# A change to a kernel

A Trainium2 kernel in raw Bass for eight cores. Each change is traced through the code before it is run; then its result is given, and at the end why.

## The inputs

From the reference program:

~~~python
kernel_name = 'mk_prb_d2_jaxref_r4_139f95'
~~~

The reference program's inputs, by name, type and shape, before any split over the cores:

~~~text
L0_attn_x: float32 [4, 1024, 256]
L0_attn_W_qkv: float32 [256, 768]
L0_attn_b_qkv: float32 [768]
L0_attn_W_out: float32 [256, 256]
L0_attn_b_out: float32 [256]
L0_ffn_Wq: float32 [256, 256]
L0_ffn_routers: float32 [255, 256]
L0_ffn_leaf_keys: float32 [256, 256]
L0_ffn_leaf_values: float32 [256, 256]
L0_ffn_Wout_w: float32 [256, 256]
L0_ffn_Wout_b: float32 [256]
L1_attn_W_kqv: float32 [256, 768]
L1_attn_b_kqv: float32 [768]
L1_attn_W_o: float32 [256, 256]
L1_attn_b_o: float32 [256]
L1_ffn_router_w: float32 [256, 8]
L1_ffn_gate_w: float32 [8, 256, 256]
L1_ffn_up_w: float32 [8, 256, 256]
L1_ffn_down_w: float32 [8, 256, 256]
L1_ffn_shared_gate_w: float32 [256, 512]
L1_ffn_shared_up_w: float32 [256, 512]
L1_ffn_shared_down_w: float32 [512, 256]
~~~

## The kernel

This version passes the check below. Parts that the changes do not touch are left out, as marked.

~~~python
from contextlib import ExitStack
import concourse.bass as bass
from concourse import mybir
F32 = mybir.dt.float32
BF16 = mybir.dt.bfloat16
F32R = mybir.dt.float32r
ACT = mybir.ActivationFunctionType
ALU = mybir.AluOpType
AX = mybir.AxisListType
P = 128
B, T, D = 4, 1024, 256
CORES = 8
PER_SEQ = CORES // B
TB = T // P
OWN = TB // PER_SEQ
C = OWN * P
KD = D // P
H, DK = 16, 16
NODE, DEPTH = 255, 8
E, ES = 8, 2
EA = E + ES
FF = 256
EPS = 1e-5
SCALE = 1.0 / DK ** 0.5
NEG = -1.0e30
LOWEST = -3.0e38
G4 = 4
NG = H // G4
RUNS = [(3, 0, 0), (2, 0, 1), (1, 0, 2)]
PART_AT = ((0, 1, 2), (2, 1, 0))
ROWS = sum(n for n, _, _ in RUNS) * DK
MAXR = 3
TG = 8
GT = P // TG
Q4 = 4
UT = P // Q4
CH = 2
NCH = TB // CH
CT_ = CH * P
ROWS_0 = ROWS + TG
MX0, MX = 64, GT * MAXR
ROWS_1 = ROWS + MAXR + OWN
KQ_UNITS = [(0, 0), (2, 0), (0, 1), (1, 0), (3, 0), (1, 1)]
A_UNITS = [(hh, i, part) for hh in range(G4) for i in range(OWN) for part in range((2 * (i + 1) * P + C - 1) // C)]
NU = len(A_UNITS)
NQ = 2 * EA
SHARED = 2 * ES
D_LAG = 3
WW = 3
NHS, NHR = 3, 3
GU = 3
ACC, CTX_BANK = 3, 5
OUT_BANK = 6
BANKS_ALONE, BANKS_BESIDE, BANKS_LAST, BANKS_END = (4, 5, 6, 7, 0, 1, 2, 3), (5, 6, 7), (4, 6, 7), (4,)
class Steps:
    def __init__(self, eng, sem):
        self.eng, self.sem, self.n = eng, sem, 0
    def did(self, instruction):
        instruction.then_inc(self.sem, 1)
        self.n += 1
        self.eng.wait_ge(self.sem, self.n)
def spread(main, other):
    merged, k = [], 0
    for i, item in enumerate(main):
        merged += [item] * (item is not None)
        upto = len(other) * (i + 1) // len(main)
        merged += other[k:upto]
        k = upto
    return merged
def key_tile(j):
    return 2 * (j % OWN) + j // OWN
def a_width(i, part):
    return min(C, 2 * (i + 1) * P - part * C)
def slot(i):
    order = []
    def of(kind, j, quads=False):
        if 0 <= j < TB:
            order.extend([(kind, 0, Q4 * j + b) for b in range(Q4)] if quads else [(kind, 0, j)])
# ... lines 79 to 110 left out
    order = []
# ... lines 112 to 123 left out
def keys_order():
    order = [e for u in range(len(KQ_UNITS)) for e in [("KQ", 0, u)] + [("KS", 0, u - 1)] * (u > 0)]
    order += [("V", 0, 0), ("KS", 0, len(KQ_UNITS) - 1)]
    return order + [("V", 0, j) for j in range(1, TB)]
def find_max(g):
    order, of_head = [], NU // G4
    for u in range(NU):
        hh, k = divmod(u, of_head)
        order.append(("A", g, u))
        if k == 2 and hh > 0:
            order.append(("NT", g, hh - 1))
        if k == of_head - 1:
            order.append(("N", g, hh))
    return order + [("NT", g, G4 - 1)]
LEAD = 8
OUTPUT = [[("O1", 0, 0), ("O2", 0, 0)], [], [("O3", 0, 0)], [("O4", 0, n) for n in range(OWN)]]
LOAD = (45, 45, 36, 36, 25, 25, 15, 15)
# ... lines 141 to 143 left out
    per_group, at = len(maxima) // (NG - 1), LEAD
    order, end = [("S0", 0, 0), ("S1", 0, 0)] + [("YT", 0, j) for j in range(OWN)], []
    for k, (g, t) in enumerate(steps):
        upto = min(len(maxima), LEAD + per_group * g + per_group * sum(LOAD[:t + 1]) // sum(LOAD))
        found, at = maxima[at:upto], max(at, upto)
        cut = [len(found) * m // 4 for m in range(5)]
        main = [(e, *steps[k + 1]) for e in ("S0", "S1") if k + 1 < len(steps)] + [("PV", g, t)]
        to = order if g < NG - 1 else end
# ... lines 152 to 174 left out
    rest = [e for i in range(OWN + 2, TB + 3) for event in slot(i)
            for e in [event] + [None] * (3 if i > TB and event[0] in ("ctx0", "clow0", "add0", "norm1", "turn1") else 0)]
# ... lines 177 to 183 left out
ALONE, BESIDE, LAST, END = orders()
ORDER = ALONE + BESIDE + LAST + END
LAST_READ = {"turn0": "xlow_ready", "qk0": "qk_whole", "vg0": "tanh_done", "max0": "m0_maxed", "negT0": "nr0_ready",
             "exp0": "e0_ready", "pv0": "c0_evac", "leafT0": "llow_ready", "out0": "x2_done",
             "turn1": "blow_ready1", "logits": "lg_evac", "routeT": "cmbT_ready", "KQ": "kq_evac", "V": "v_evac",
             "A": "a_maxed", "NT": "nr_ready", "YT": "y_added", "CT": "cn_done", "O1": "wolow_ready"}
PER_GROUP = {"A": NU, "NT": G4, "CT": 1}
KEPT = {("G", 0, 0): [0], ("U", 0, 0): [1], ("G", 0, 1): [2], ("D", 0, 0): range(ACC, ACC + KD), ("PV", 0, 0): [CTX_BANK],
        ("O3", 0, 0): [OUT_BANK, OUT_BANK + 1]}
def share_banks():
    bank, before, last = {}, {}, {}
    for part, ring in ((ALONE, BANKS_ALONE), (BESIDE, BANKS_BESIDE), (LAST, BANKS_LAST), (END, BANKS_END)):
        turn = 0
        for event in part:
            if event[0] in LAST_READ:
                bank[event] = ring[turn % len(ring)]
                turn += 1
                before[event] = [last[bank[event]]] if bank[event] in last else []
                last[bank[event]] = event
            elif event in KEPT:
                before[event] = [last[n] for n in KEPT[event] if n in last]
    return bank, before
BANK, BANK_BEFORE = share_banks()
def build(nc, x, rows, w_qkv, b_qkv, w_out, b_out0, wq, routersT, leafT, woutT, wout_b, w_kqv, b_kqv, b_cols, w_o,
          b_o, router_w, w_gate, w_up, w_down, out):
    ctx = ExitStack()
    with ctx:
        def sb(name, shape, dt=F32):
            return ctx.enter_context(nc.sbuf_tensor(name, shape, dt))
# ... lines 213 to 222 left out
        bcols = sb("bcols", [P, 4 * KD])
        ident = sb("ident", [P, P])
        identb = sb("identb", [P, P], BF16)
        mask_q = sb("mask_q", [P, P], BF16)
        mask_k = sb("mask_k", [P, P], BF16)
# ... lines 228 to 237 left out
        nmp = sb("nmp", [P, G4, OWN, 2])
        nm = sb("nm", [P, G4, OWN])
        nmr = sb("nmr", [P, G4, OWN])
        ns = sb("ns", [P, G4, OWN, MAXR], BF16)
        rc = sb("rc", [P, NG, OWN, G4])
        LG = sb("LG", [P, OWN, E])
        LP = sb("LP", [P, OWN, E])
        CMB = sb("CMB", [P, OWN, E])
# ... lines 246 to 249 left out
        AREA = 40224
        base = nc.sbuf_base
        arena = sb("arena", [P, AREA])
        free, pieces = [0], []
        def take(shape, dt=F32, rows=P):
            words = 1
            for n in shape:
                words *= n
            if dt == BF16:
                words //= 2
            pieces.append(nc.alloc_sbuf_tensor_at(f"piece{len(pieces)}", [rows, *shape], dt, offset=base + 4 * free[0]))
            free[0] += (words + 7) // 8 * 8
            assert free[0] <= AREA, free[0]
            return pieces[-1][(slice(None),) * (1 + len(shape))]
# ... lines 264 to 281 left out
        partsK = take([KD, 3, T], BF16)
        partsQ = take([KD, 3, C], BF16)
        KS = [take([G4, T], BF16) for _ in range(2)]
        QS = [take([G4, C], BF16) for _ in range(2)]
        vaug = take([TB, H, 32])
        XF = [take([C]) for _ in range(2)]
# ... lines 288 to 296 left out
        HS = [take([C]) for _ in range(NHS)]
        HR = [take([2, C], F32R) for _ in range(NHR)]
# ... lines 299 to 313 left out
        KS += [take([G4, T], BF16) for _ in range(2)]
        QS += [take([G4, C], BF16) for _ in range(2)]
        PT = [take([G4, C]) for _ in range(2)]
        ctxN = take([OWN, D])
        CA = take([C])
        cT = [take([2, C], F32R) for _ in range(KD)]
        YT = take([KD, C])
        assert free[0] <= end_at
        PS = ctx.enter_context(nc.psum_tensor("PS", [P, 8, C], F32))
        scr_rows = nc.dram_tensor("scr_rows", rows.shape, BF16).ap()
        scr_qk0 = nc.dram_tensor("scr_qk0", (NCH, 2, CH, Q4, 3, DK, H // KD, KD, UT), BF16).ap()
        scr_v0 = nc.dram_tensor("scr_v0", (TB, H, TG, GT, DK), F32).ap()
        scr_c0 = nc.dram_tensor("scr_c0", (TB, Q4, 2 * KD, DK // KD, H, P // Q4), F32).ap()
        scr_k = nc.dram_tensor("scr_k", (KD, 3, DK, H // KD, T), BF16).ap()
        scr_q = nc.dram_tensor("scr_q", (KD, 3, DK, H // KD, C), BF16).ap()
        scr_cmb = nc.dram_tensor("scr_cmb", (E, C), F32).ap()
        scr_own = nc.dram_tensor("scr_own", (2, TG, UT), BF16).ap()
        flat_rows, flat_in = scr_rows.rearrange("a b -> (a b)"), rows.rearrange("a b -> (a b)")
        K0 = (MAXR + TG) * P
        K1 = (MAXR + OWN) * T
        rows_k0, rows_q0 = scr_own[0], scr_own[1]
        rows_k1 = flat_rows[2 * K0:2 * K0 + K1].rearrange("(r t) -> r t", t=T)
        rows_q1 = flat_rows[2 * K0 + K1:2 * K0 + K1 + (MAXR + OWN) * C].rearrange("(r t) -> r t", t=C)
        s = {name: ctx.enter_context(nc.semaphore(name)) for name in (
            "folds_loaded bcols_loaded x_loaded others_loaded w0_loaded w_loaded rows_stored own_stored const_done pick_ready fold_done high_done low_done "
# ... lines 339 to 346 left out
            "parts_stored v_done v_evac lg_done lg_evac lshifted lprobs_ready cmb_ready cmbT_done cmbT_ready "
# ... lines 348 to 352 left out
        stack_0, stack = [s[f"stacked{j}"] for j in range(TB)], [s[f"stack{g}"] for g in range(NG)]
# ... lines 354 to 356 left out
        def bank_reads(event):
            return [(s[LAST_READ[kind]], g * PER_GROUP.get(kind, 0) + n + 1) for kind, g, n in BANK_BEFORE.get(event, ())]
        def buffer0(j):
            return 1 if j // CH == 1 else 0
        LAST_IN_PLACE = {j: max((b for b in range(j) if (buffer0(b), b % CH) == (buffer0(j), j % CH)), default=None) for j in range(TB)}
        STACK_DMAS = [2 * len(RUNS) + 2 * (LAST_IN_PLACE[j] is None) for j in range(TB)]
        def tokens(j, n=P):
            return slice(j % OWN * P, j % OWN * P + n)
        def quad_columns(stack_, rows_, u, c):
            j, b = divmod(u, Q4)
            return stack_[buffer0(j)][0:rows_, j % CH, c, :, :].rearrange("p h (t b) -> p b (h t)", b=Q4)[:, b, :]
        def key_columns(part, half_):
            return part.rearrange("p (s c t) -> p s c t", c=2, t=P)[:, :, half_, :]
        in_tiles = lambda a: a.rearrange("p (s t) -> p s t", t=P)
# ... lines 371 to 377 left out
        def _(sp):
# ... lines 379 to 381 left out
            def load_expert(e):
                if e >= 2:
                    sp.wait_ge(s["elow_done"], e - 1)
                for o, w in enumerate((w_gate, w_up, w_down)):
                    sp.dma_start(raw[e % 2][:, :, o * FF:(o + 1) * FF], wv(w[e])).then_inc(raw_loaded[e % 2], 16)
            def load_runs(dst, keys, part, sem):
                at = 0
                for n, q_part, k_part in RUNS:
                    sp.dma_start(dst[at * DK:(at + n) * DK, :, :], part(k_part if keys else q_part, n)).then_inc(sem, 16)
                    at += n
            def load_rows(j):
                for dst, src in ((QS0[buffer0(j)], rows_q0), (KS0[buffer0(j)], rows_k0)):
                    to = dst[ROWS:ROWS_0, j % CH, :, :, :].rearrange("p c h t -> p (c h) t")
                    sp.dma_start(to, src.unsqueeze(1).to_broadcast([TG, Q4 * H, UT])).then_inc(stack_0[j], 16)
# ... lines 396 to 407 left out
            for kind, g, n in ORDER:
# ... lines 409 to 447 left out
                elif kind == "routeT":
                    sp.wait_ge(s["cmbT_ready"], 1)
                    sp.dma_start(scr_cmb, cT8).then_inc(s["cmb_stored"], 16)
                elif kind == "KS" and n % 3 == 2:
                    m = n // 3
                    sp.wait_ge(s["parts_ready"], n + 1)
                    sp.dma_start(scr_k[m].rearrange("a d h t -> (d h) a t"), partsK[:, m, :, :]).then_inc(s["parts_stored"], 16)
                    sp.dma_start(scr_q[m].rearrange("a d h t -> (d h) a t"), partsQ[:, m, :, :]).then_inc(s["parts_stored"], 16)
                elif kind == "KS" and n in (3, 4) or kind == "YE":
                    for g_ in {3: (0,), 4: (1,), 0: (2, 3)}[n]:
                        sp.wait_ge(s["parts_stored"], 32 * (1 if g_ < 2 else 2))
                        if g_ == 0:
                            sp.wait_ge(s["rows_stored"], 16)
                        if g_ >= 2:
                            sp.wait_ge(s["y_done"], NQ)
                        h0 = g_ % 2 * G4
                        for dst, scr, side in ((KS[g_], scr_k, 1), (QS[g_], scr_q, 0)):
                            part = lambda p, k: scr[g_ // 2, p:p + k, :, h0:h0 + G4, :].rearrange("a d h t -> (a d) h t")
                            load_runs(dst, side == 1, part, stack[g_])
                        for dst, src, w in ((KS[g_], rows_k1, T), (QS[g_], rows_q1, C)):
                            sp.dma_start(dst[ROWS:ROWS_1, :, :], src.unsqueeze(1).to_broadcast([MAXR + OWN, G4, w])).then_inc(stack[g_], 16)
# ... lines 469 to 473 left out
        def _(pool):
            G = nc.gpsimd
            step = Steps(pool, s["p_step"])
            for side in range(2):
                own = flat_in[side * K0 + MAXR * P:(side + 1) * K0].rearrange("(r t g) -> r t g", t=TG, g=GT)
                G.dma_start(scr_own[side].rearrange("r (t b) -> r t b", b=Q4), own[:, :, 0:Q4]).then_inc(s["own_stored"], 16)
            G.dma_start(scr_rows, rows).then_inc(s["rows_stored"], 16)
            G.memset(one[:, :], 1.0)
            step.did(G.memset(half[:, :], -0.5))
            def power(at, n, count):
                pool.wait_ge(s["var_ready"], count)
                G.tensor_tensor(rstd[:, at:at + n], var[:, at:at + n], half[:, 0:n], ALU.pow).then_inc(s["rstd_ready"], 1)
            step.did(G.memset(ident[:, :], 0.0))
            step.did(G.affine_select(out=ident[:, :], in_=ident[:, :], compare_op=ALU.not_equal, fill=1.0,
                                     base=0, pattern=[[-1, P]], channel_multiplier=1))
            G.tensor_scalar(ones_r[:, :], ident[0:2, :], 0.0, 1.0, ALU.mult, ALU.add).then_inc(s["consts_ready"], 1)
            power(0, OWN, 1)
            pool.wait_ge(s["blow_ready"], 1)
            G.dma_start(bias_r[1:2, :], blow.bitcast(F32)).then_inc(s["bias_ready"], 16)
            for i in range(2):
                G.memset(V0[i][:, :, DK:32], 1.0).then_inc(s["ones_ready"], 1)
            step.did(G.memset(mask_q[:, :], 0.0))
            step.did(G.memset(mask_k[:, :], 0.0))
            step.did(G.affine_select(out=mask_q[:, :], in_=mask_q[:, :], compare_op=ALU.is_ge, fill=NEG,
                                     base=0, pattern=[[-1, P]], channel_multiplier=1))
            step.did(G.affine_select(out=mask_k[:, :], in_=mask_k[:, :], compare_op=ALU.is_ge, fill=NEG,
                                     base=0, pattern=[[1, P]], channel_multiplier=-1))
            G.tensor_scalar(identb[:, :], ident[:, :], 1.0, None, ALU.mult).then_inc(s["const_done"], 1)
            pool.wait_ge(s["const_done"], 1)
            step.did(G.memset(pick, 1.0))
            step.did(G.affine_select(out=pick, in_=pick, compare_op=ALU.is_ge, fill=0.0,
                                     base=0, pattern=[[-MAXR, GT], [0, P]], channel_multiplier=1))
            G.affine_select(out=pick, in_=pick, compare_op=ALU.is_ge, fill=0.0,
                            base=MAXR - 1, pattern=[[MAXR, GT], [0, P]], channel_multiplier=-1).then_inc(s["pick_ready"], 1)
            pool.wait_ge(s["pick_ready"], 1)
            def grow_tree(j):
# ... lines 510 to 524 left out
            for kind, g, n in ORDER:
# ... lines 526 to 535 left out
                elif kind == "M":
# ... lines 537 to 540 left out
                    else:
                        r = n // 2 - ES
                        if n % 2 == 0:
                            pool.wait_ge(cb_loaded[r % 2], 16 * (r // 2 + 1))
                        G.tensor_tensor(h, h, cb[r % 2], ALU.mult).then_inc(s["hf_ready"], 1)
                elif kind == "X":
                    pool.wait_ge(s["hhigh_ready"], n + 1)
                    pool.wait_ge(s["hf_ready"], n + 1)
                    G.tensor_tensor(HR[n % NHR][:, 1, :], HS[n % NHS], HR[n % NHR][:, 0, :].bitcast(F32),
                                    ALU.subtract).then_inc(s["hlow_ready"], 1)
                elif kind == "KQ" and n == 0:
                    pool.wait_ge(s["x2_done"], TB)
                    G.memset(vaug[:, :, :, DK:32], 1.0).then_inc(s["aug_ready"], 1)
        @block.vector
        def _(dve):
            V = nc.vector
            step = Steps(dve, s["d_step"])
            def low(to, whole, high):
                return V.tensor_tensor(to, whole, high.bitcast(F32), ALU.subtract)
            def variances(tile0, at, n):
                for j in range(n):
                    i = V.bn_stats(st[:, at + j, :], xs[:, tile0 + j, :])
                step.did(i)
                for j in range(n):
                    i = V.bn_aggr(mv[:, at + j, :], st[:, at + j, :])
                step.did(i)
                V.tensor_scalar(var[:, at:at + n], mv[:, at:at + n, 1], EPS, None, ALU.add).then_inc(s["var_ready"], 1)
# ... lines 568 to 573 left out
            def normed(to, j, at):
                return V.tensor_scalar(to, xs[:, j, :], mv[:, at:at + 1, 0], rstd[:, at:at + 1], ALU.subtract, ALU.mult)
            def negated_parts(nm_, rest, to):
                step.did(V.tensor_scalar(to[0], nm_, -1.0, None, ALU.mult))
                step.did(V.scalar_tensor_tensor(rest, nm_, -1.0, to[0], ALU.mult, ALU.subtract))
                step.did(V.tensor_copy(to[1], rest))
                return V.tensor_tensor(to[2], rest, to[1], ALU.subtract)
# ... lines 581 to 596 left out
                V.tensor_tensor(CMB[:, :, :], LP[:, :, :], CMB[:, :, :], ALU.subtract).then_inc(s["cmb_ready"], 1)
            for kind, g, n in ORDER:
# ... lines 599 to 688 left out
                elif kind == "YT":
                    dve.wait_ge(s["yT_done"], n + 1)
                    V.tensor_tensor(xs[:, n, :], PS[:, BANK[event], 0:D], xs[:, n, :], ALU.add).then_inc(s["y_added"], 1)
                elif kind == "KS":
                    blk, half_ = KQ_UNITS[n]
                    if blk < KD:
                        to = [key_columns(partsK[:, blk, PART_AT[1][p], :], half_) for p in range(3)]
                        whole = in_tiles(XF[n % 2])
                    else:
                        to = [partsQ[:, blk - KD, p, :] for p in range(3)]
                        whole = XF[n % 2]
                    dve.wait_ge(s["kq_evac"], n + 1)
                    step.did(V.tensor_tensor(whole, whole, to[0], ALU.subtract))
                    step.did(V.tensor_copy(to[1], whole))
                    V.tensor_tensor(to[2], whole, to[1], ALU.subtract).then_inc(s["parts_ready"], 1)
                elif kind == "A":
                    hh, i, part = A_UNITS[n]
                    dve.wait_ge(s["a_scored"], g * NU + n + 1)
                    V.tensor_reduce(nmp[:, hh, i, part:part + 1], PS[:, BANK[event], 0:a_width(i, part)], AX.X,
                                    ALU.max).then_inc(s["a_maxed"], 1)
                elif kind == "N":
                    dve.wait_ge(s["a_maxed"], g * NU + (n + 1) * (NU // G4))
                    if g > 0:
                        dve.wait_ge(s["nsT_done"], (g - 1) * G4 + n + 1)
                    step.did(V.tensor_reduce(nm[:, n, :], nmp[:, n, :, :], AX.X, ALU.max))
                    negated_parts(nm[:, n, :], nmr[:, n, :], [ns[:, n, :, p] for p in range(MAXR)]).then_inc(s["ns_ready"], 1)
# ... lines 715 to 734 left out
        def _(act):
            A = nc.scalar
            def spread_weights(r):
                src = scr_cmb[r:r + 1, :].partition_broadcast(P).rearrange("p o t -> p (o t)")
                act.dma_start(cb[r % 2], src).then_inc(cb_loaded[r % 2], 16)
            act.wait_ge(s["w0_loaded"], 16)
            A.copy(w0_r[:, 0, :, 0:2 * D], w0_s[:, :, 0:2 * D]).then_inc(s["high_done"], 1)
            for kind, g, n in ORDER:
# ... lines 743 to 852 left out
                elif kind == "YE":
                    act.wait_ge(s["y_done"], NQ)
                    A.copy(YT, PS[:, ACC:ACC + KD, :]).then_inc(s["y_evac"], 1)
                elif kind == "KQ":
                    blk, half_ = KQ_UNITS[n]
# ... lines 858 to 860 left out
                    if n >= 2:
                        act.wait_ge(s["parts_ready"], n - 1)
                    bias = bcols[:, 2 * KD + blk:2 * KD + blk + 1]
                    A.activation(XF[n % 2], PS[:, BANK[event], :], ACT.Identity, bias=bias)
                    if blk < KD:
                        to, whole = key_columns(partsK[:, blk, PART_AT[1][0], :], half_), in_tiles(PS[:, BANK[event], :])
                    else:
                        to, whole = partsQ[:, blk - KD, 0, :], PS[:, BANK[event], :]
                    A.activation(to, whole, ACT.Identity, bias=bias).then_inc(s["kq_evac"], 1)
                elif kind == "V":
                    act.wait_ge(s["v_done"], n + 1)
                    act.wait_ge(s["aug_ready"], 1)
                    A.copy(vaug[:, key_tile(n), :, 0:DK],
                           PS[:, BANK[event], 0:D].rearrange("p (h d) -> p h d", d=DK)).then_inc(s["v_evac"], 1)
                elif kind == "NT":
                    act.wait_ge(s["nsT_done"], g * G4 + n + 1)
                    A.copy(QS[g][ROWS:ROWS + MAXR, n, :], PS[ROWS:ROWS + MAXR, BANK[event], :]).then_inc(s["nr_ready"], 1)
# ... lines 878 to 893 left out
        def _(pe):
            M = nc.tensor
            def three(to, left, right, start, stop=True, blocks=range(KD)):
                passes = [(k, a, z) for k in blocks for a, z in ((0, 0), (0, 1), (1, 0))]
                for n, (k, a, z) in enumerate(passes):
                    last = M.matmul(to, left(a, k), right(z, k), start=start and n == 0, stop=stop and n + 1 == len(passes))
                return last
            def bias(to, at, n):
                M.matmul(to, ones_r[:, 0:P], bias_r[:, at:at + n], start=True, stop=False)
            pe.wait_ge(s["consts_ready"], 1)
            for kind, g, n in ORDER:
# ... lines 905 to 907 left out
                if kind == "weights0" and n == 2:
                    pe.wait_ge(s["folds_loaded"], 64)
                    for bank, left, right in ((0, wq_s, rT_s), (2, lT_s, wwT_s)):
                        for m in range(KD):
# ... lines 912 to 1029 left out
                elif kind == "V":
                    pe.wait_ge(s["blow_ready1"], n + 1)
                    to = PS[:, BANK[event], 0:D]
                    bias(to, BV, D)
                    three(to, lambda a, k: xb[:, n // OWN, a, k, tokens(n)],
                          lambda z, k: w1_r[:, z, k, 2 * D:3 * D], False).then_inc(s["v_done"], 1)
                elif kind == "A":
                    hh, i, part = A_UNITS[n]
                    w = a_width(i, part)
                    if n == 0:
                        pe.wait_ge(stack[g], 16 * (2 * len(RUNS) + 2))
                        pe.wait_ge(s["const_done"], 1)
                    own = 2 * i * P - part * C
                    masked = 0 <= own < w
                    last = M.matmul(PS[:, BANK[event], 0:w], QS[g][0:ROWS_1, hh, i * P:(i + 1) * P],
                                    KS[g][0:ROWS_1, hh, part * C:part * C + w], start=True, stop=not masked)
                    if masked:
                        last = M.matmul(PS[:, BANK[event], own:own + P], identb[:, :], mask_q[:, :], start=False, stop=True)
                    last.then_inc(s["a_scored"], 1)
                elif kind == "NT":
                    pe.wait_ge(s["ns_ready"], g * G4 + n + 1)
                    for j in range(OWN):
                        last = M.matmul(PS[ROWS:ROWS + MAXR, BANK[event], j * P:(j + 1) * P], ns[:, n, j, :], identb[:, :],
                                        start=True, stop=True)
                    last.then_inc(s["nsT_done"], 1)
                elif kind in ("S0", "S1"):
                    p, q0 = int(kind[1]), n // 2 * P
                    if n == 0:
                        pe.wait_ge(s["nr_ready"], g * G4 + 2 * p + 2)
                        if g == 0 and p == 0:
                            pe.wait_ge(s["hs_ready"], NQ)
                            pe.wait_ge(s["y_evac"], 1)
                    if 2 * (g * TB + n) + p >= 2:
                        pe.wait_ge(s["p_ready"], 2 * (g * TB + n) + p - 1)
                    own = n % 2 == 0
                    for hh in (2 * p, 2 * p + 1):
                        last = M.matmul(PS[:, hh, 0:C - q0], KS[g][0:ROWS_1, hh, n * P:(n + 1) * P], QS[g][0:ROWS_1, hh, q0:C],
                                        start=True, stop=not own)
                        if own:
                            last = M.matmul(PS[:, hh, 0:P], identb[:, :], mask_k[:, :], start=False, stop=True)
                    last.then_inc(s["s_scored"], 1)
                elif kind == "PV":
                    q0 = n // 2 * P
                    pe.wait_ge(s["p_ready"], 2 * (g * TB + n) + 2)
                    if n == 0:
                        pe.wait_ge(s["v_evac"], TB)
                        if g > 0:
                            pe.wait_ge(s["c_evac"], g)
# ... lines 1078 to 1101 left out
def kernel(**inputs):
# ... lines 1103 to 1129 left out
    of_pair = mark(np.arange(OWN)[:, None] == pairs)
# ... lines 1131 to 1135 left out
        rows = np.concatenate([r.ravel() for r in (
            np.ones((MAXR, P), np.float32), own_token,
            np.zeros((MAXR, P), np.float32), np.where(own_token > 0, np.float32(0), np.float32(NEG)),
            np.ones((MAXR, T), np.float32), other_tile,
            np.zeros((MAXR, C), np.float32), np.where((of_pair > 0) & (h == 0), np.float32(NEG), np.float32(0)))])
        laid.append({k: np.ascontiguousarray(v) for k, v in {"x": mine, "rows": rows.reshape(P, -1), **same}.items()})
    nc = bacc.Bacc("TRN2", target_bir_lowering=False, num_devices=CORES)
    aps = [nc.dram_tensor(f"in_{k}", v.shape, mybir.dt.from_np(v.dtype), kind="ExternalInput").ap() for k, v in laid[0].items()]
    out = nc.dram_tensor("out_0", (C, D), F32, kind="ExternalOutput").ap()
    build(nc, *aps, out)
    r = run_bass_kernel_spmd(nc, [{f"in_{k}": v for k, v in m.items()} for m in laid], core_ids=list(range(CORES)))
    whole = np.empty((B, OWN, PER_SEQ, P, D), np.float32)
# ... lines 1148 to 1152 left out
~~~

## The check

Each version is built for the chip and then run in the instruction-level simulator with its race detector on. The run must end, and the outputs must be finite and agree with the reference within bounds. A version can fail by a data race, a semaphore race, a deadlock, NaN or inf, wrong values, a read of memory that it has not written, or a refusal by the build. The simulator fills memory that was never written with NaN and refuses most reads of bytes that still belong to an earlier tile.

## Change 1, to the kernel above

~~~diff
--- before.py
+++ after.py
@@ -39,9 +39,13 @@
 CT_ = CH * P
 ROWS_0 = ROWS + TG
 MX0, MX = 64, GT * MAXR
-ROWS_1 = ROWS + MAXR + OWN
+HALF = P // 2
+ADDED = MAXR + OWN
+RUNS_Q, RUNS_K = ((0, 2), (2, 1)), ((0, 1), (1, 2))
+ROWS_1 = ADDED + 3 * DK
+PAIRS = G4 // 2
 KQ_UNITS = [(0, 0), (2, 0), (0, 1), (1, 0), (3, 0), (1, 1)]
-A_UNITS = [(hh, i, part) for hh in range(G4) for i in range(OWN) for part in range((2 * (i + 1) * P + C - 1) // C)]
+A_UNITS = [(p, s, i, part) for p in range(PAIRS) for i in range(OWN) for part in range((2 * (i + 1) * P + C - 1) // C) for s in range(2)]
 NU = len(A_UNITS)
 NQ = 2 * EA
 SHARED = 2 * ES
@@ -126,15 +130,15 @@
     order += [("V", 0, 0), ("KS", 0, len(KQ_UNITS) - 1)]
     return order + [("V", 0, j) for j in range(1, TB)]
 def find_max(g):
-    order, of_head = [], NU // G4
+    order, of_pair = [], NU // PAIRS
     for u in range(NU):
-        hh, k = divmod(u, of_head)
+        p, k = divmod(u, of_pair)
         order.append(("A", g, u))
-        if k == 2 and hh > 0:
-            order.append(("NT", g, hh - 1))
-        if k == of_head - 1:
-            order.append(("N", g, hh))
-    return order + [("NT", g, G4 - 1)]
+        if k == 3 and p > 0:
+            order.append(("NT", g, p - 1))
+        if k == of_pair - 1:
+            order.append(("N", g, p))
+    return order + [("NT", g, PAIRS - 1)]
 LEAD = 8
 OUTPUT = [[("O1", 0, 0), ("O2", 0, 0)], [], [("O3", 0, 0)], [("O4", 0, n) for n in range(OWN)]]
 LOAD = (45, 45, 36, 36, 25, 25, 15, 15)
@@ -185,9 +189,9 @@
 ORDER = ALONE + BESIDE + LAST + END
 LAST_READ = {"turn0": "xlow_ready", "qk0": "qk_whole", "vg0": "tanh_done", "max0": "m0_maxed", "negT0": "nr0_ready",
              "exp0": "e0_ready", "pv0": "c0_evac", "leafT0": "llow_ready", "out0": "x2_done",
-             "turn1": "blow_ready1", "logits": "lg_evac", "routeT": "cmbT_ready", "KQ": "kq_evac", "V": "v_evac",
+             "turn1": "blow_ready1", "logits": "lg_evac", "routeT": "cmbT_ready", "KQ": "parts_ready", "V": "v_evac",
              "A": "a_maxed", "NT": "nr_ready", "YT": "y_added", "CT": "cn_done", "O1": "wolow_ready"}
-PER_GROUP = {"A": NU, "NT": G4, "CT": 1}
+PER_GROUP = {"A": NU, "NT": PAIRS, "CT": 1}
 KEPT = {("G", 0, 0): [0], ("U", 0, 0): [1], ("G", 0, 1): [2], ("D", 0, 0): range(ACC, ACC + KD), ("PV", 0, 0): [CTX_BANK],
         ("O3", 0, 0): [OUT_BANK, OUT_BANK + 1]}
 def share_banks():
@@ -223,8 +227,9 @@
         bcols = sb("bcols", [P, 4 * KD])
         ident = sb("ident", [P, P])
         identb = sb("identb", [P, P], BF16)
-        mask_q = sb("mask_q", [P, P], BF16)
-        mask_k = sb("mask_k", [P, P], BF16)
+        ident2 = sb("ident2", [P, 2, P], BF16)
+        mask_q = sb("mask_q", [P, 2, P], BF16)
+        mask_k = sb("mask_k", [P, 2, P], BF16)
         one = sb("one", [P, 1])
         half = sb("half", [P, OWN])
         st = sb("st", [P, 2 * TB, 6])
@@ -279,12 +284,11 @@
         xn = [take([D]) for _ in range(2)]
         experts_at = free[0]
         free[0] = 0
-        partsK = take([KD, 3, T], BF16)
-        partsQ = take([KD, 3, C], BF16)
-        KS = [take([G4, T], BF16) for _ in range(2)]
-        QS = [take([G4, C], BF16) for _ in range(2)]
+        partsK = take([KD, 2, T], F32R)
+        partsQ = take([KD, 2, C], F32R)
+        KS = [take([PAIRS, T], F32R) for _ in range(2)]
+        QS = [take([PAIRS, C], F32R) for _ in range(2)]
         vaug = take([TB, H, 32])
-        XF = [take([C]) for _ in range(2)]
         assert free[0] <= experts_at
         free[0] = experts_at
         ww = [take([2, KD, 3 * FF], F32R) for _ in range(WW)]
@@ -311,8 +315,8 @@
         QS0.append(take([CH, Q4, H, UT], BF16))
         assert free[0] <= end_at - KD * 3 * D
         free[0] = experts_at
-        KS += [take([G4, T], BF16) for _ in range(2)]
-        QS += [take([G4, C], BF16) for _ in range(2)]
+        KS += [take([PAIRS, T], F32R) for _ in range(2)]
+        QS += [take([PAIRS, C], F32R) for _ in range(2)]
         PT = [take([G4, C]) for _ in range(2)]
         ctxN = take([OWN, D])
         CA = take([C])
@@ -320,22 +324,21 @@
         YT = take([KD, C])
         assert free[0] <= end_at
         PS = ctx.enter_context(nc.psum_tensor("PS", [P, 8, C], F32))
-        scr_rows = nc.dram_tensor("scr_rows", rows.shape, BF16).ap()
         scr_qk0 = nc.dram_tensor("scr_qk0", (NCH, 2, CH, Q4, 3, DK, H // KD, KD, UT), BF16).ap()
         scr_v0 = nc.dram_tensor("scr_v0", (TB, H, TG, GT, DK), F32).ap()
         scr_c0 = nc.dram_tensor("scr_c0", (TB, Q4, 2 * KD, DK // KD, H, P // Q4), F32).ap()
-        scr_k = nc.dram_tensor("scr_k", (KD, 3, DK, H // KD, T), BF16).ap()
-        scr_q = nc.dram_tensor("scr_q", (KD, 3, DK, H // KD, C), BF16).ap()
+        scr_k = nc.dram_tensor("scr_k", (KD, 2, DK, H // KD, T), F32).ap()
+        scr_q = nc.dram_tensor("scr_q", (KD, 2, DK, H // KD, C), F32).ap()
         scr_cmb = nc.dram_tensor("scr_cmb", (E, C), F32).ap()
         scr_own = nc.dram_tensor("scr_own", (2, TG, UT), BF16).ap()
-        flat_rows, flat_in = scr_rows.rearrange("a b -> (a b)"), rows.rearrange("a b -> (a b)")
+        flat_rows = rows.rearrange("a b -> (a b)")
         K0 = (MAXR + TG) * P
         K1 = (MAXR + OWN) * T
         rows_k0, rows_q0 = scr_own[0], scr_own[1]
         rows_k1 = flat_rows[2 * K0:2 * K0 + K1].rearrange("(r t) -> r t", t=T)
         rows_q1 = flat_rows[2 * K0 + K1:2 * K0 + K1 + (MAXR + OWN) * C].rearrange("(r t) -> r t", t=C)
         s = {name: ctx.enter_context(nc.semaphore(name)) for name in (
-            "folds_loaded bcols_loaded x_loaded others_loaded w0_loaded w_loaded rows_stored own_stored const_done pick_ready fold_done high_done low_done "
+            "folds_loaded bcols_loaded x_loaded others_loaded w0_loaded w_loaded own_stored const_done pick_ready fold_done high_done low_done "
             "rest_done brow_loaded bsum_ready blow_ready bias_ready consts_ready ones_ready raw0 raw1 ehigh_done elow_done "
             "d_step p_step "
             "var_ready rstd_ready xn_ready xT_done xhigh_ready xlow_ready qk_done qk_whole qk_evac split_ready "
@@ -367,6 +370,8 @@
             return stack_[buffer0(j)][0:rows_, j % CH, c, :, :].rearrange("p h (t b) -> p b (h t)", b=Q4)[:, b, :]
         def key_columns(part, half_):
             return part.rearrange("p (s c t) -> p s c t", c=2, t=P)[:, :, half_, :]
+        def scores(stack_, p, s_, at, n):
+            return stack_[HALF * s_:HALF * s_ + ROWS_1, p, at:at + n]
         in_tiles = lambda a: a.rearrange("p (s t) -> p s t", t=P)
         in_blocks = lambda a: a.rearrange("p (k t) -> p k t", k=KD)
         token_order = lambda a: a.rearrange("p (t c b) -> p c t b", c=Q4, b=Q4)
@@ -451,21 +456,8 @@
                 elif kind == "KS" and n % 3 == 2:
                     m = n // 3
                     sp.wait_ge(s["parts_ready"], n + 1)
-                    sp.dma_start(scr_k[m].rearrange("a d h t -> (d h) a t"), partsK[:, m, :, :]).then_inc(s["parts_stored"], 16)
-                    sp.dma_start(scr_q[m].rearrange("a d h t -> (d h) a t"), partsQ[:, m, :, :]).then_inc(s["parts_stored"], 16)
-                elif kind == "KS" and n in (3, 4) or kind == "YE":
-                    for g_ in {3: (0,), 4: (1,), 0: (2, 3)}[n]:
-                        sp.wait_ge(s["parts_stored"], 32 * (1 if g_ < 2 else 2))
-                        if g_ == 0:
-                            sp.wait_ge(s["rows_stored"], 16)
-                        if g_ >= 2:
-                            sp.wait_ge(s["y_done"], NQ)
-                        h0 = g_ % 2 * G4
-                        for dst, scr, side in ((KS[g_], scr_k, 1), (QS[g_], scr_q, 0)):
-                            part = lambda p, k: scr[g_ // 2, p:p + k, :, h0:h0 + G4, :].rearrange("a d h t -> (a d) h t")
-                            load_runs(dst, side == 1, part, stack[g_])
-                        for dst, src, w in ((KS[g_], rows_k1, T), (QS[g_], rows_q1, C)):
-                            sp.dma_start(dst[ROWS:ROWS_1, :, :], src.unsqueeze(1).to_broadcast([MAXR + OWN, G4, w])).then_inc(stack[g_], 16)
+                    for scr, parts in ((scr_k, partsK), (scr_q, partsQ)):
+                        sp.dma_start(scr[m].rearrange("a d h t -> (d h) a t"), parts[:, m, :, :].bitcast(F32)).then_inc(s["parts_stored"], 16)
                 elif kind == "O4" and n >= OWN:
                     sp.wait_ge(s["wo_added"], n + 1)
                     sp.dma_start(out.rearrange("(n p) d -> p n d", p=P)[:, n - OWN, :], xs[:, n - OWN, :]).then_inc(s["stored"], 16)
@@ -475,9 +467,8 @@
             G = nc.gpsimd
             step = Steps(pool, s["p_step"])
             for side in range(2):
-                own = flat_in[side * K0 + MAXR * P:(side + 1) * K0].rearrange("(r t g) -> r t g", t=TG, g=GT)
+                own = flat_rows[side * K0 + MAXR * P:(side + 1) * K0].rearrange("(r t g) -> r t g", t=TG, g=GT)
                 G.dma_start(scr_own[side].rearrange("r (t b) -> r t b", b=Q4), own[:, :, 0:Q4]).then_inc(s["own_stored"], 16)
-            G.dma_start(scr_rows, rows).then_inc(s["rows_stored"], 16)
             G.memset(one[:, :], 1.0)
             step.did(G.memset(half[:, :], -0.5))
             def power(at, n, count):
@@ -492,12 +483,14 @@
             G.dma_start(bias_r[1:2, :], blow.bitcast(F32)).then_inc(s["bias_ready"], 16)
             for i in range(2):
                 G.memset(V0[i][:, :, DK:32], 1.0).then_inc(s["ones_ready"], 1)
-            step.did(G.memset(mask_q[:, :], 0.0))
-            step.did(G.memset(mask_k[:, :], 0.0))
-            step.did(G.affine_select(out=mask_q[:, :], in_=mask_q[:, :], compare_op=ALU.is_ge, fill=NEG,
-                                     base=0, pattern=[[-1, P]], channel_multiplier=1))
-            step.did(G.affine_select(out=mask_k[:, :], in_=mask_k[:, :], compare_op=ALU.is_ge, fill=NEG,
-                                     base=0, pattern=[[1, P]], channel_multiplier=-1))
+            step.did(G.memset(mask_q[:, :, :], 0.0))
+            step.did(G.memset(mask_k[:, :, :], 0.0))
+            step.did(G.memset(ident2[:, :, :], 0.0))
+            for side in range(2):
+                for tile, compare, fill, sign in ((mask_q, ALU.is_ge, NEG, 1), (mask_k, ALU.is_ge, NEG, -1), (ident2, ALU.not_equal, 1.0, 1)):
+                    to = tile[HALF * side:HALF * (side + 1), :, :]
+                    step.did(G.affine_select(out=to, in_=to, compare_op=compare, fill=fill, base=0,
+                                             pattern=[[sign * HALF, 2], [-sign, P]], channel_multiplier=sign))
             G.tensor_scalar(identb[:, :], ident[:, :], 1.0, None, ALU.mult).then_inc(s["const_done"], 1)
             pool.wait_ge(s["const_done"], 1)
             step.did(G.memset(pick, 1.0))
@@ -548,6 +541,21 @@
                     pool.wait_ge(s["hf_ready"], n + 1)
                     G.tensor_tensor(HR[n % NHR][:, 1, :], HS[n % NHS], HR[n % NHR][:, 0, :].bitcast(F32),
                                     ALU.subtract).then_inc(s["hlow_ready"], 1)
+                elif kind == "V" and n in (1, 3) or kind == "YE":
+                    for g_ in {1: (0,), 3: (1,), 0: (2, 3)}[n]:
+                        pool.wait_ge(s["parts_stored"], 32 * (1 if g_ < 2 else 2))
+                        if g_ >= 2:
+                            pool.wait_ge(s["y_done"], NQ)
+                        for side in range(2):
+                            h0 = g_ % 2 * G4 + side
+                            for dst, scr, runs in ((KS[g_], scr_k, RUNS_K), (QS[g_], scr_q, RUNS_Q)):
+                                for at, n_parts in runs:
+                                    to = HALF * side + ADDED + at * DK
+                                    G.dma_start(dst[to:to + n_parts * DK, :, :],
+                                                 scr[g_ // 2, 0:n_parts, :, h0:h0 + G4 - 1:2, :].rearrange("a d p t -> (a d) p t")).then_inc(stack[g_], 16)
+                            for dst, src, w in ((KS[g_], rows_k1, T), (QS[g_], rows_q1, C)):
+                                G.dma_start(dst[HALF * side:HALF * side + ADDED, :, :],
+                                             src.unsqueeze(1).to_broadcast([ADDED, PAIRS, w])).then_inc(stack[g_], 16)
                 elif kind == "KQ" and n == 0:
                     pool.wait_ge(s["x2_done"], TB)
                     G.memset(vaug[:, :, :, DK:32], 1.0).then_inc(s["aug_ready"], 1)
@@ -691,27 +699,27 @@
                     V.tensor_tensor(xs[:, n, :], PS[:, BANK[event], 0:D], xs[:, n, :], ALU.add).then_inc(s["y_added"], 1)
                 elif kind == "KS":
                     blk, half_ = KQ_UNITS[n]
+                    bias = bcols[:, 2 * KD + blk:2 * KD + blk + 1]
+                    got = PS[:, BANK["KQ", 0, n], :]
                     if blk < KD:
-                        to = [key_columns(partsK[:, blk, PART_AT[1][p], :], half_) for p in range(3)]
-                        whole = in_tiles(XF[n % 2])
+                        high, rest = (key_columns(partsK[:, blk, p, :], half_) for p in range(2))
+                        got = in_tiles(got)
                     else:
-                        to = [partsQ[:, blk - KD, p, :] for p in range(3)]
-                        whole = XF[n % 2]
+                        high, rest = (partsQ[:, blk - KD, p, :] for p in range(2))
                     dve.wait_ge(s["kq_evac"], n + 1)
-                    step.did(V.tensor_tensor(whole, whole, to[0], ALU.subtract))
-                    step.did(V.tensor_copy(to[1], whole))
-                    V.tensor_tensor(to[2], whole, to[1], ALU.subtract).then_inc(s["parts_ready"], 1)
+                    V.scalar_tensor_tensor(rest, got, bias, high.bitcast(F32), ALU.add, ALU.subtract).then_inc(s["parts_ready"], 1)
                 elif kind == "A":
-                    hh, i, part = A_UNITS[n]
+                    p, side, i, part = A_UNITS[n]
                     dve.wait_ge(s["a_scored"], g * NU + n + 1)
-                    V.tensor_reduce(nmp[:, hh, i, part:part + 1], PS[:, BANK[event], 0:a_width(i, part)], AX.X,
+                    V.tensor_reduce(nmp[:, 2 * p + side, i, part:part + 1], PS[:, BANK[event], 0:a_width(i, part)], AX.X,
                                     ALU.max).then_inc(s["a_maxed"], 1)
                 elif kind == "N":
-                    dve.wait_ge(s["a_maxed"], g * NU + (n + 1) * (NU // G4))
+                    dve.wait_ge(s["a_maxed"], g * NU + (n + 1) * (NU // PAIRS))
                     if g > 0:
-                        dve.wait_ge(s["nsT_done"], (g - 1) * G4 + n + 1)
-                    step.did(V.tensor_reduce(nm[:, n, :], nmp[:, n, :, :], AX.X, ALU.max))
-                    negated_parts(nm[:, n, :], nmr[:, n, :], [ns[:, n, :, p] for p in range(MAXR)]).then_inc(s["ns_ready"], 1)
+                        dve.wait_ge(s["nsT_done"], (g - 1) * PAIRS + n + 1)
+                    of = slice(2 * n, 2 * n + 2)
+                    step.did(V.tensor_reduce(nm[:, of, :], nmp[:, of, :, :], AX.X, ALU.max))
+                    negated_parts(nm[:, of, :], nmr[:, of, :], [ns[:, of, :, r] for r in range(MAXR)]).then_inc(s["ns_ready"], 1)
                 elif kind == "CT":
                     dve.wait_ge(s["ctxT_done"], g + 1)
                     got = PS[:, BANK[event], :].rearrange("p (q h e) -> p q h e", q=OWN, h=G4)
@@ -858,23 +866,23 @@
                     act.wait_ge(s["kq_done"], n + 1)
                     if n == 0:
                         act.wait_ge(s["x2_done"], TB)
-                    if n >= 2:
-                        act.wait_ge(s["parts_ready"], n - 1)
-                    bias = bcols[:, 2 * KD + blk:2 * KD + blk + 1]
-                    A.activation(XF[n % 2], PS[:, BANK[event], :], ACT.Identity, bias=bias)
+                    got = PS[:, BANK[event], :]
                     if blk < KD:
-                        to, whole = key_columns(partsK[:, blk, PART_AT[1][0], :], half_), in_tiles(PS[:, BANK[event], :])
+                        to, got = key_columns(partsK[:, blk, 0, :], half_), in_tiles(got)
                     else:
-                        to, whole = partsQ[:, blk - KD, 0, :], PS[:, BANK[event], :]
-                    A.activation(to, whole, ACT.Identity, bias=bias).then_inc(s["kq_evac"], 1)
+                        to = partsQ[:, blk - KD, 0, :]
+                    A.activation(to, got, ACT.Identity, bias=bcols[:, 2 * KD + blk:2 * KD + blk + 1]).then_inc(s["kq_evac"], 1)
                 elif kind == "V":
                     act.wait_ge(s["v_done"], n + 1)
                     act.wait_ge(s["aug_ready"], 1)
                     A.copy(vaug[:, key_tile(n), :, 0:DK],
                            PS[:, BANK[event], 0:D].rearrange("p (h d) -> p h d", d=DK)).then_inc(s["v_evac"], 1)
                 elif kind == "NT":
-                    act.wait_ge(s["nsT_done"], g * G4 + n + 1)
-                    A.copy(QS[g][ROWS:ROWS + MAXR, n, :], PS[ROWS:ROWS + MAXR, BANK[event], :]).then_inc(s["nr_ready"], 1)
+                    act.wait_ge(s["nsT_done"], g * PAIRS + n + 1)
+                    for side in range(2):
+                        at = slice(HALF * side, HALF * side + MAXR)
+                        last = A.copy(QS[g][at, n, :], PS[at, BANK[event], :])
+                    last.then_inc(s["nr_ready"], 1)
                 elif kind in ("S0", "S1"):
                     p, w = int(kind[1]), C - n // 2 * P
                     if p == 0 and g * TB + n >= 2:
@@ -900,6 +908,9 @@
                 return last
             def bias(to, at, n):
                 M.matmul(to, ones_r[:, 0:P], bias_r[:, at:at + n], start=True, stop=False)
+            def masked_tile(to, side, mask, which):
+                at = slice(HALF * side, HALF * (side + 1))
+                return M.matmul(to, ident2[at, which, :], mask[at, which, :], start=False, stop=which == 1)
             pe.wait_ge(s["consts_ready"], 1)
             for kind, g, n in ORDER:
                 event = (kind, g, n)
@@ -1034,39 +1045,41 @@
                     three(to, lambda a, k: xb[:, n // OWN, a, k, tokens(n)],
                           lambda z, k: w1_r[:, z, k, 2 * D:3 * D], False).then_inc(s["v_done"], 1)
                 elif kind == "A":
-                    hh, i, part = A_UNITS[n]
+                    p, side, i, part = A_UNITS[n]
                     w = a_width(i, part)
                     if n == 0:
-                        pe.wait_ge(stack[g], 16 * (2 * len(RUNS) + 2))
+                        pe.wait_ge(stack[g], 16 * 12)
                         pe.wait_ge(s["const_done"], 1)
                     own = 2 * i * P - part * C
                     masked = 0 <= own < w
-                    last = M.matmul(PS[:, BANK[event], 0:w], QS[g][0:ROWS_1, hh, i * P:(i + 1) * P],
-                                    KS[g][0:ROWS_1, hh, part * C:part * C + w], start=True, stop=not masked)
-                    if masked:
-                        last = M.matmul(PS[:, BANK[event], own:own + P], identb[:, :], mask_q[:, :], start=False, stop=True)
+                    last = M.matmul(PS[:, BANK[event], 0:w], scores(QS[g], p, side, i * P, P), scores(KS[g], p, side, part * C, w),
+                                    start=True, stop=not masked)
+                    for which in range(2 * masked):
+                        last = masked_tile(PS[:, BANK[event], own:own + P], side, mask_q, which)
                     last.then_inc(s["a_scored"], 1)
                 elif kind == "NT":
-                    pe.wait_ge(s["ns_ready"], g * G4 + n + 1)
-                    for j in range(OWN):
-                        last = M.matmul(PS[ROWS:ROWS + MAXR, BANK[event], j * P:(j + 1) * P], ns[:, n, j, :], identb[:, :],
-                                        start=True, stop=True)
+                    pe.wait_ge(s["ns_ready"], g * PAIRS + n + 1)
+                    for side in range(2):
+                        for j in range(OWN):
+                            last = M.matmul(PS[HALF * side:HALF * side + MAXR, BANK[event], j * P:(j + 1) * P], ns[:, 2 * n + side, j, :],
+                                            identb[:, :], start=True, stop=True)
                     last.then_inc(s["nsT_done"], 1)
                 elif kind in ("S0", "S1"):
                     p, q0 = int(kind[1]), n // 2 * P
                     if n == 0:
-                        pe.wait_ge(s["nr_ready"], g * G4 + 2 * p + 2)
+                        pe.wait_ge(s["nr_ready"], g * PAIRS + p + 1)
                         if g == 0 and p == 0:
                             pe.wait_ge(s["hs_ready"], NQ)
                             pe.wait_ge(s["y_evac"], 1)
                     if 2 * (g * TB + n) + p >= 2:
                         pe.wait_ge(s["p_ready"], 2 * (g * TB + n) + p - 1)
                     own = n % 2 == 0
-                    for hh in (2 * p, 2 * p + 1):
-                        last = M.matmul(PS[:, hh, 0:C - q0], KS[g][0:ROWS_1, hh, n * P:(n + 1) * P], QS[g][0:ROWS_1, hh, q0:C],
+                    for side in range(2):
+                        last = M.matmul(PS[:, 2 * p + side, 0:C - q0], scores(KS[g], p, side, n * P, P), scores(QS[g], p, side, q0, C - q0),
                                         start=True, stop=not own)
-                        if own:
-                            last = M.matmul(PS[:, hh, 0:P], identb[:, :], mask_k[:, :], start=False, stop=True)
+                    for which in range(2 * own):
+                        for side in range(2):
+                            last = masked_tile(PS[:, 2 * p + side, 0:P], side, mask_k, which)
                     last.then_inc(s["s_scored"], 1)
                 elif kind == "PV":
                     q0 = n // 2 * P
~~~

### Trace

**Step 1. The hunks.**
- Constants: HALF=64, ADDED=7, ROWS_1=55, PAIRS=2, RUNS_Q/RUNS_K; A_UNITS becomes (p, s, i, part).
- `find_max`: N and NT per pair.
- LAST_READ["KQ"] becomes "parts_ready"; PER_GROUP["NT"] becomes 2.
- SBUF: `ident2` added, masks doubled; partsK, partsQ, KS and QS become F32R; XF goes.
- DRAM: scr_rows goes, scr_k and scr_q become two F32 parts; `rows_stored` goes.
- SP: the parts store is kept; the stack-loading branch goes.
- Pool: half masks, and stack loading at V 1, V 3 and YE.
- DVE: KS is one instruction reading PSUM; A and N work by pair.
- ACT: one KQ activation; NT makes two copies.
- PE: scores on 64-row halves, `masked_tile`, NT at partitions 0 and 64.

**Step 2. Counts of the maxima.** For i=0..3 the parts number 1, 1, 2, 2, so six per head. With two sides and two pairs NU=24, as before, and `of_pair`=12. Units 0..11 are pair 0. N 0 follows u=11, NT 0 follows u=15, N 1 follows u=23, NT 1 ends the list. N waits for `a_maxed` at 24g+12(n+1): 12, then 24 for g=0, both reached. `ns_ready` and `nsT_done` rise by one per pair, and S waits for `nr_ready` at 2g+p+1, the last being 8. A group's list has 28 events. The printed pacing releases 8+28g+26 by t=6, enough to hold the next group's 28 before its S0 at t=7. The rest of attention_order is left out; the printed part closes this count.

**Step 3. Do the stacked rows multiply to the right sums?** K runs ((0,1),(1,2)) give high, high, low; Q runs ((0,2),(2,1)) give high, low, high. The products are hh, hl, lh at rows 7..54 of each half. Rows 0..2 are ones in K and zeros, later the negated maxima, in Q; rows 3..6 are the tile selectors. Side 1 sits at 64..118. `h0:h0+G4-1:2` with h0=1 gives heads 1 and 3, matching `2 * p + side`. Rows 55..63 are never read, so the gap does no harm.

**Step 4. Masks.** `ident2` has a one at t = 64w + r, and the two matmuls over w sum to mask[64w+r, n]. mask_q keeps 64w+r-t >= 0; mask_k keeps the opposite sign. That works if affine_select counts channels from the operand's first partition; the Trainium skill does not say. It stays a small residue.

**Step 5. Two row tiles in one PSUM bank?** The skill's PSUM page says different row tiles must not write one bank together. In A, score and mask use the same side, hence the same rows. In S, side 0 goes to bank 2p and side 1 to bank 2p+1. A's bank reuse waits for `a_maxed` through `bank_reads`. NT contracts over all 128 rows and writes quadrants 0 and 2. No pair of row tiles meets in a bank.

**Step 6. KQ and KS.** ACT reads `PS[:, BANK[event], :]`, writes high, and increments `kq_evac`. DVE waits for n+1, then reads the same bank, the bias and high, and writes rest. It has one PSUM tensor, one SBUF tensor and a pointer scalar, which is legal. The bank's next user waits for `parts_ready`, so the read by DVE is covered. XF's removed wait `parts_ready >= n-1` guarded XF only; the new targets for units 0..5 are disjoint.

**Step 7. Engine for the casts.** A float32r destination always casts, which is SWDGE only by the skill's DMA page. The new stack loads are `G.dma_start`, on that queue. The SP stores read `.bitcast(F32)` into F32, so they do not cast. Per group: two sides, times four part runs plus two row loads, give 12 DMAs, and PE waits for 16*12=192. The count agrees.

**Step 8. Space.** partsK grows 1024 words and partsQ 512, XF gives back 1024: 2 KiB more. `experts_at` depends on left-out lines, so the total cannot be formed. The growth is small.

**Step 9. The waits that left with the SP block.** The removed branch at KS 3 did `sp.wait_ge(s["parts_stored"], 32 * (1 if g_ < 2 else 2))`, that is 32, and also waited for `rows_stored`. The latter goes with scr_rows and is not missed. What did the former order? SP issued the stores of m=0 at KS 2, then blocked at KS 3 until all 32 had arrived, and only later, at KS 5, issued m=1. So no increment of m=1 could help meet the wait at 32.

Now SP's printed branch runs KS 2: wait `parts_ready` >= 3, then two DMAs adding 16 each to `parts_stored` (32). KS 3 and KS 4 match nothing printed. At KS 5: wait `parts_ready` >= 6, then two more DMAs on the same semaphore (64). `parts_ready` comes from DVE computing KS 5, which depends on `kq_evac` and PSUM banks, and on no store having landed.

Pool waits at V 1, which `keys_order` puts after KS 5: `pool.wait_ge(s["parts_stored"], 32 * (1 if g_ < 2 else 2))` with 32. Four DMAs can be in flight on that one semaphore. Example: scr_k[0] at 14, scr_q[0] at 14, scr_k[1] at 4: the total is 32 and the wait passes while two engines' shares of scr_k[0] are outstanding.

**Step 10. Does anything else order m=0 before m=1?** Both sets are on SP's queue, but the skill's DMA page says completion is not FIFO per issuing engine, and warns of exactly two DMAs in flight sharing a semaphore. Pool's wait comes after, and SP does not wait on Pool in the printed branch. ACT and DVE wait for no store in KQ and KS. Left-out SP branches could hold waits on other things, but no printed producer carries "m=0 landed" except `parts_stored` itself, and its early waiter on SP was removed. The suspicion stands: different increments can meet the wait at 32. Pool's read of scr_k[0] and scr_q[0] is then unordered with their store. V 3 waits for the same 32 and is no better; YE waits for 64, which needs all four.

**Step 11. Remaining places.** QS rows 0..2 are overwritten by ACT after `nsT_done`, itself behind all of that pair's A units through `a_maxed`. DMAs into KS[2] and KS[3] wait for `y_done`. Both hold.

**Step 12. Weighing.** The arithmetic, counts and banks trace through. The one fault is the lost SP wait between the two sets of stores, which leaves 32 ambiguous. It shows first at the semaphore, with a data race on scr_k and scr_q as its consequence. The forecast is a semaphore race; the doubt is whether the detector takes DMAs of one queue as ordered, and how affine_select counts channels.

Verdict before the run: it fails with a semaphore race (chance of passing: 24 in 100).

### Result

The version failed with a semaphore race.

~~~text
SemaphoreRace: Pool (I-782) waits for semaphore $183 parts_stored >= 32, which can be met by SP (I-353) (incremented it to 16), SP (I-354) (incremented it to 32) and also by SP (I-356) (incremented it to 48), SP (I-357) (incremented it to 64): on hardware the wait may pass after either.
~~~

## Trying a fix

Steps 9 and 10 found this fault. I-353 and I-354 are the m=0 stores, I-356 and I-357 the m=1 stores, and I-782 is Pool's wait for `parts_stored` >= 32. SP must again wait for 32 before it issues m=1, which serves V 1 and V 3.

~~~diff
--- before.py
+++ after.py
@@ -457,4 +457,6 @@
                     m = n // 3
                     sp.wait_ge(s["parts_ready"], n + 1)
+                    if m > 0:
+                        sp.wait_ge(s["parts_stored"], 32 * m)
                     for scr, parts in ((scr_k, partsK), (scr_q, partsQ)):
                         sp.dma_start(scr[m].rearrange("a d h t -> (d h) a t"), parts[:, m, :, :].bitcast(F32)).then_inc(s["parts_stored"], 16)
~~~

The increments of m=1 now come after both increments that the waits for 32 count, so 32 means that both m=0 stores have landed. At KS 5 only those two DMAs are in flight, and neither needs a later event, so no deadlock arises. Counts, banks and space stay the same. The risk left is a fault hidden so far: the channel count of `affine_select`, or an order that the removed SP waits gave to left-out branches. Chance of passing: 77 in 100.

The patched version passed the check.

The run confirms that a wait on SP between the two pairs of stores is enough for the check; the patched version was not run on a chip. The patch cures the fault and gives up the overlap of the m=1 stores with the m=0 stores. "only those two DMAs are in flight" holds for the printed DMAs on `parts_stored`; others may be in flight. "SP must again wait for 32" names one cure: a semaphore per m would also do.

## Why change 1 failed

The rule comes from the skill's DMA page: of two DMAs in flight on one semaphore, the later one's early engine completions can fill the count. A later increment is safe if it is ordered after the increments that the wait counted. Before the change, SP's own wait at `KS` 3 gave that order. A chip could be harmed too: Pool could load from `scr_k[0]` or `scr_q[0]` before the data landed (not run).

The trace in hindsight. Steps 9 and 10 decided it, and they hold.

The pacing part of step 2 rests on the left-out lines that build `maxima`, so its sentence that the printed part closes this count is wrong. Step 4 left open how `affine_select` counts channels; the patched version passed with the same half masks, which settles that for the simulator only. Step 12's doubt whether the detector orders DMAs of one queue is settled: it does not take the first pair as landed before the second. The data race named there as a consequence was not shown by the message; the patched version passed with the race detector on.

To carry over. When a wait for a partial DMA count moves from the issuing engine to another engine, check whether that wait also kept the next DMAs on the same semaphore from being issued; if it did, and nothing else orders them, each batch needs its own semaphore, or another wait must stand between the batches, or the moved wait must be for the count of both batches.
